# A change to a kernel

A Trainium2 kernel in Tile. Each change is traced through the code before it is run; then its result is given, and at the end why.

## The inputs

The reference program's inputs, by name, type and shape:

~~~text
x: float32 [8, 2048, 256]
adj: int32 [2048, 2048]
L0_gnn_Wq: float32 [256, 256]
L0_gnn_bq: float32 [256]
L0_gnn_Wk: float32 [256, 256]
L0_gnn_bk: float32 [256]
L0_gnn_Wv: float32 [256, 256]
L0_gnn_bv: float32 [256]
L0_gnn_Wo: float32 [256, 256]
L0_gnn_bo: float32 [256]
L0_gnn_gamma: float32 [256]
L0_gnn_beta: float32 [256]
L1_gnn_W: float32 [256, 256]
L1_gnn_a: float32 [128]
~~~

## The kernel

This version passes the check below. Parts that the changes do not touch are left out, as marked.

~~~python
from contextlib import ExitStack
import concourse.bass as bass
import concourse.tile as tile
from concourse import mybir
from concourse.masks import make_identity
from concourse._compat import with_exitstack
F32 = mybir.dt.float32
BF16 = mybir.dt.bfloat16
I32 = mybir.dt.int32
FP8 = mybir.dt.float8e5
AF = mybir.ActivationFunctionType
ALU = mybir.AluOpType
PSUM = bass.MemoryType.PSUM
P = 128
EPS = 1e-5
GONE = -float(2**53)
NEG_MAX = -3.0e38
EDGE = 80.0
FULL = 57344.0
def bcast(ap, axis, n):
    ap = ap.unsqueeze(axis)
    shape = list(ap.shape)
    shape[axis] = n
    return ap.broadcast_to(shape)
def mean_rstd(nc, small, mv, n, tag):
    rstd = small.tile([P, n], F32, tag=tag, name=tag)
    nc.vector.tensor_scalar(rstd, mv[:, :, 1], EPS, None, ALU.add)
    nc.scalar.activation(rstd, rstd, AF.Sqrt)
    nc.vector.reciprocal(rstd, rstd)
    return rstd
def row_stats(nc, small, mv, row):
    st = small.tile([P, 6], F32, tag="st", name="st")
    nc.vector.bn_stats(st, row)
    nc.vector.bn_aggr(mv, st)
# ... lines 35 to 37 left out
):
    nc = tc.nc
    B, N, F = x.shape
    H = 4
    DH = F // H
    QB = 512
    HALF = 2 * QB
    NQB = N // QB
    NKT = N // P
    NCH = N // 256
    NT = QB // P
    FC = F // P
    const = ctx.enter_context(tc.tile_pool(name="const_l", bufs=1))
    big = ctx.enter_context(tc.tile_pool(name="big", bufs=2))
    small = ctx.enter_context(tc.tile_pool(name="small", bufs=2))
    ctx.enter_context(tc.manual_schedule())
    first_layer = ctx.enter_context(ExitStack())
    weights_of = first_layer.enter_context(tc.tile_pool(name="first_e", bufs=10))
    psum = first_layer.enter_context(tc.tile_pool(name="first_psum", bufs=1, space=PSUM))
    rest = []
    def pair(dtype=F32):
        n = QB if dtype == F32 else 2 * QB
        return psum.tile([P, 2, n], dtype, tag="big", name="big", bufs=3)
    def banks(name):
        return [psum.tile([P, QB], F32, tag=f"both{k}", name=name) for k in range(2)]
    def aux(dtype=F32):
        return rest[0] if rest else pair(dtype)[:, 0, :]
    def heads_tile(name, tag, bufs=2):
        return big.tile([P, 2, QB], F32, tag=tag, name=name, bufs=bufs)
    def load(rows, blk):
        xb = big.tile([P, NT, F], F32, tag="x", name="x", bufs=3)
        nc.sync.dma_start(xb, rows[blk * QB : (blk + 1) * QB, :].rearrange("(t p) f -> p t f", p=P))
        return xb
    def ahead(rows):
        coming = load(rows, 0)
        for blk in range(NQB):
            xb = coming
            if blk + 1 < NQB:
                coming = load(rows, blk + 1)
            yield xb
    power = const.tile([P, 1], F32, tag="power", name="power")
    nc.vector.memset(power, -0.5)
    def norms():
        rstd = small.tile([P, NKT], F32, tag="rstd", name="rstd", bufs=3)
        off = small.tile([P, NKT], F32, tag="off", name="off", bufs=3)
        return rstd, off
    def roots(mv, rstd, off, of):
        nc.gpsimd.tensor_scalar(rstd[:, of], mv[:, of, 1], EPS, None, ALU.add)
        nc.gpsimd.tensor_tensor(rstd[:, of], rstd[:, of], power.broadcast_to([P, of.stop - of.start]), ALU.pow)
        nc.gpsimd.tensor_scalar(off[:, of], mv[:, of, 0], -1.0, None, ALU.mult)
        nc.gpsimd.tensor_tensor(off[:, of], off[:, of], rstd[:, of], ALU.mult)
    def normal(xb, blk, two, norm):
        rstd, off = norm
        hs = []
        for t in (2 * two, 2 * two + 1):
            n = blk * NT + t
            h = big.tile([P, F], F32, tag="h", name="h", bufs=3)
            nc.scalar.activation(
                h, xb[:, t, :], AF.Relu, scale=rstd[:, n : n + 1], bias=off[:, n : n + 1]
            )
            hs.append(h)
        return hs
    def narrow(to, lhsT, rhs, start, stop, columns=range(0, P, 32)):
        for j, n in enumerate(columns):
            nc.tensor.matmul(
                to[32 * j : 32 * j + 32], lhsT[:, n : n + 32], rhs, start=start, stop=stop
            )
    def mixed(t):
        return [256 * c + 64 * t + r for c in range(2) for r in (0, 32)]
    def flip(to, tile):
        nc.tensor.transpose(to, tile, ident)
    def turn(hs, two, hT):
        ps = aux().rearrange("p (t c r) -> p c t r", t=2, c=FC)
        for u in range(2):
            for c in range(FC):
                flip(ps[:, c, u, :], hs[u][:, c * P : (c + 1) * P])
        nc.scalar.copy(
            hT[:, :, two * 256 : (two + 1) * 256].rearrange("p c (t r) -> p c t r", t=2), ps
        )
# ... lines 117 to 121 left out
                narrow(
                    ps[:, u, :],
                    hT[:, ic, :],
                    rhs[:, ic, :],
                    start=(ic == 0),
                    stop=(ic == FC - 1),
                    columns=mixed(t),
                )
        return ps
    aside = []
    quiet = []
    here = [-3]
    def later(k=1):
        n = here[0]
        while here[0] < n + k:
            yield False
    def tick():
        moved = False
        for steps_of in list(quiet):
            got = next(steps_of, quiet)
            if got is quiet:
                quiet.remove(steps_of)
            moved = moved or got is not False
        return moved
    def advance(all_of=True, mask_first=False):
        moved = all_of and tick()
        for steps_of in sorted(aside, key=lambda steps_of: mask_first and steps_of is not all_limits):
            got = next(steps_of, aside)
            if got is aside:
                aside.remove(steps_of)
            moved = moved or got is not False
            if got is None:
                if here[0] < 0:
                    aside.append(aside.pop(aside.index(steps_of)))
                break
        return moved
    def drain(until=lambda: False):
        while not until() and advance():
            pass
    limit = const.tile([P, NQB, NKT, QB], FP8, tag="limit", name="limit")
    below = const.tile([P, NQB, 2 * NT], I32, tag="below", name="below")
    made = []
    identb = const.tile([P, P], BF16, tag="identb", name="identb")
    nc.vector.tensor_copy(identb, ident)
    ones = const.tile([P, 32], F32, tag="ones", name="ones")
    nc.vector.memset(ones, 1.0)
    adj_in = [big.tile([P, 1024], I32, tag="kv", name="adj_in", bufs=12) for _ in range(3)]
    masks = big.tile([P, 2, 1024], BF16, tag="kv", name="masks", bufs=12)
    def in_tiles(keys, t):
        return keys.rearrange("p (c t r) -> p t c r", c=2, t=NT)[:, t]
    def limits():
        parts = [(qb, t, half) for qb in range(NQB) for t in range(NT) for half in range(2)]
        def fetch(k):
            qb, t, half = parts[k]
            q0 = qb * QB + t * P
            raw = adj_in[k % 3]
            nc.sync.dma_start(raw, adj[q0 : q0 + P, half * 1024 : (half + 1) * 1024])
            return raw
        def cast(k):
            m = masks[:, k % 2, :]
            nc.scalar.copy(
                m.rearrange("p (b t c r) -> p b c t r", b=2, t=NT, c=2),
                raws[k].rearrange("p (b c t r) -> p b c t r", b=2, c=2, t=NT),
            )
            qb, t, half = parts[k]
            nc.vector.tensor_reduce(
                below[:, qb, 2 * t + half : 2 * t + half + 1], raws[k], mybir.AxisListType.X, ALU.min
            )
            return m
# ... lines 191 to 194 left out
        for k, (qb, t, half) in enumerate(parts):
            if k + 3 < len(parts):
                raws.append(fetch(k + 3))
            ps = aux(BF16).rearrange("p (k q) -> p k q", q=P)
# ... lines 199 to 203 left out
            )
            if k + 1 < len(parts):
                m = cast(k + 1)
            if (t, half) == (NT - 1, 1):
                made.append(qb)
            yield
            while here[0] < 0 and made:
                yield False
    qkv, norm_of = {}, {}
    TURN = (3, NCH + 3, 2 * NCH + 3, 3 * NCH + 3)
    ITEMS = {
        "k": (5, NCH + 5, 2 * NCH + 7, 3 * NCH + 5),
        "v": (7, NCH + 7, 3 * NCH + 1, 3 * NCH + 7),
        "q": (9, NCH + 9, 2 * NCH + 5, 4 * NCH + 1),
    }
    def first_of(b):
        return (b - 1) * NQB * NCH
    def block(b, blk, xb, turned, qs, ks, vs):
        def due(slot):
            while b and here[0] < first_of(b) + slot:
                yield False
        rows, hT = [], None
        for two in range(NT // 2):
            yield from due(TURN[blk] - 1 + two)
            rows.append(normal(xb, blk, two, norm_of[b]))
            yield two == 0
            yield from due(TURN[blk] + two)
            if two == 0:
                hT = big.tile([P, FC, QB], F32, tag="hT", name="hT", bufs=1)
            turn(rows.pop(), two, hT)
            yield
        turned.append(blk)
        while b == 1 and len(made) < NQB:
            yield False
        for name in ("qkv" if blk == 2 else "kvq"):
            if name == "v":
                yield from due(ITEMS[name][blk])
                r = big.tile([P, NT, F], F32, tag="kv", name="v", bufs=12)
# ... lines 242 to 249 left out
            if name == "q":
                r = big.tile([P, FC, QB], F32, tag="q", name="qT", bufs=4)
            else:
                r = big.tile([P, FC, QB], F32, tag="kv", name="kT", bufs=12)
            for oc in range(FC):
# ... lines 255 to 267 left out
                if oc == FC - 1:
                    (qs if name == "q" else ks).append(r)
                yield
    def batch(b):
        qkv[b] = ([], [], [])
        rstd, off = norm_of[b] = norms()
        mv = small.tile([P, NKT, 2], F32, tag="mv", name="mv", bufs=1)
        ready, turned = [], []
        def slot():
            n = here[0]
            while b and here[0] < n + 1:
                yield False
        def statistics():
            for blk in range(NQB):
                while (
                    here[0] < first_of(b) + TURN[blk] - 5 or len(turned) < blk
                    if b > 1
                    else blk > len(turned) + 1
                ):
                    yield False
                xb = load(x[b], blk)
                yield True
                for two in range(NT // 2):
                    yield from slot()
                    for t in (2 * two, 2 * two + 1):
                        row_stats(nc, small, mv[:, blk * NT + t, :], xb[:, t, :])
                roots(mv, rstd, off, slice(blk * NT, (blk + 1) * NT))
                yield from slot()
                ready.append(xb)
        quiet.append(statistics())
        for blk in range(NQB):
            while len(ready) <= blk:
                yield False
            yield from block(b, blk, ready[blk], turned, *qkv[b])
# ... lines 302 to 305 left out
    PART = {"q": 0.5 / EDGE, "k": 1.0}
    wT = {}
    for name, w in (("q", Wq), ("k", Wk), ("v", Wv), ("o", Wo)):
        raw = big.tile([P, FC, F], F32, tag=f"c{len(wT) % 2}", name="w_raw", bufs=1)
        nc.sync.dma_start(raw, w.rearrange("(c p) f -> p c f", p=P))
        if name == "k":
            next(all_limits)
        wT[name] = const.tile([P, FC, F], F32, tag=f"w{name}", name=f"w{name}")
# ... lines 314 to 321 left out
    for name, v in (("q", bq), ("k", bk)):
        bcol[name] = const.tile([P, FC], F32, tag=f"b{name}", name=f"b{name}")
        nc.sync.dma_start(bcol[name], v.rearrange("(c p) -> p c", p=P))
    nc.scalar.mul(bcol["q"], bcol["q"], PART["q"])
    brow = {}
    for name, v in (("o", bo), ("gamma", gamma), ("beta", beta)):
        brow[name] = const.tile([P, F], F32, tag=f"r{name}", name=f"r{name}")
        nc.sync.dma_start(brow[name], v.partition_broadcast(P))
    bv_col = small.tile([P, 2], F32, tag="bv", name="bv", bufs=1)
    nc.sync.dma_start(bv_col, bv.rearrange("(s p) -> p s", p=P))
    spread_bv = big.tile([P, 2, P], F32, tag="h", name="spread_bv", bufs=3)
    nc.vector.tensor_copy(spread_bv, bcast(bv_col, 2, P))
    def bias():
        ps = aux()[:, :F]
        for s in range(2):
            nc.tensor.matmul(
                ps, spread_bv[:, s, :], wT["o"][:, s, :], start=(s == 0), stop=(s == 1)
            )
        nc.vector.scalar_tensor_tensor(brow["o"], ps, float(NCH), brow["o"], ALU.mult, ALU.add)
        yield
    both_of = const.tile([P, 32], F32, tag="both_of", name="both_of")
# ... lines 343 to 345 left out
    def scores(qb, blk, t, hp, qs, ks):
        ps = pair()
        for c in range(2):
            for hh in range(2):
                own = slice(hh * DH, (hh + 1) * DH)
                keys = 256 * c + 64 * t
                nc.tensor.matmul(
                    ps[64 * c : 64 * c + 64, hh, :],
                    ks[blk][own, hp, keys : keys + 64],
                    qs[qb][own, hp, :],
                    start=True,
                    stop=True,
                )
        e = weights_of.tile([P, 2, QB], F32, tag="E", name="E")
        nc.vector.scalar_tensor_tensor(
            e, ps, -0.5, bcast(limit[:, qb, NT * blk + t, :], 1, 2), ALU.max, ALU.min
        )
        return e
    def exponential(e):
        nc.scalar.activation(e, e, AF.Exp, scale=0.25 * EDGE)
    def weigh(hp, t, e, v, both):
        for hh in range(2):
            mine = slice((2 * hp + hh) * DH, (2 * hp + hh + 1) * DH)
            for c in range(2):
                own = slice(64 * c, 64 * c + 64)
                nc.tensor.matmul(
                    both[c][64 * hh : 64 * hh + 64, :],
                    v[own, t, mine],
                    e[own, hh, :],
                    start=(t == 0),
                    stop=(t == NT - 1),
                )
    def add_up(added, sums):
        for hh in range(2):
            for half in range(2):
                n = 2 * hh + half
                nc.tensor.matmul(
                    sums[32 * n : 32 * n + 32, :],
                    both_of,
                    added[:, hh, half * 256 : (half + 1) * 256],
                    start=True,
                    stop=True,
                )
    def divide(sums):
        s = big.tile([P, 256], F32, tag="s", name="s", bufs=1)
        nc.scalar.copy(s, sums)
        got = small.tile([P, 16], F32, tag="sum", name="sum")
        nc.sync.dma_start(got, s[0:P:16, :].rearrange("n (j i) -> n j i", i=16))
        return got
    def spread(got):
        nc.vector.reciprocal(got, got)
        held = dram.tile([8, 256], F32, tag="inv", name="inv", bufs=3)
        nc.sync.dma_start(held.rearrange("n (j i) -> (n j) i", i=16), got)
        r = big.tile([P, 2, 2, 256], F32, tag="c0", name="r", bufs=1)
        for hh in range(2):
            nc.sync.dma_start(
                r[64 * hh : 64 * hh + 64].rearrange("p n c q -> p (n c q)"),
                held[4 * hh : 4 * hh + 4, :].rearrange("n q -> (n q)").partition_broadcast(64),
            )
        return r
    def accumulate(acc, both, r, first):
        for c in range(2):
            new = first and c == 0
            ours = both[c].rearrange("p (n q) -> p n q", n=2)
            to = acc.rearrange("p (n q) -> p n q", n=2) if new else ours
            nc.vector.tensor_tensor(to, ours, r[:, :, c, :], ALU.mult)
            if not new:
                nc.vector.tensor_tensor(acc, both[c], acc, ALU.add)
    def finish(b, qb, acc):
        n = here[0]
        rstd, off = norm_of[b]
        made_o = []
        def until(k):
            while here[0] < n + k:
                yield False
        def output():
            yield from until(4)
            while not made_o:
                yield False
            (o,) = made_o
            for two in range(NT // 2):
                yield from until(4 + two)
                ps = aux().rearrange("p (t f) -> p t f", t=2)
                for u in range(2):
                    t = 2 * two + u
                    for part in range(2):
                        narrow(
                            ps[:, u, :],
                            acc[:, part, t * P : (t + 1) * P],
                            wT["o"][:, part, :],
                            start=(part == 0),
                            stop=(part == 1),
                        )
                mine = o[:, 2 * two : 2 * two + 2, :]
                nc.vector.tensor_tensor(mine, mine, ps, ALU.add)
                if two == 1:
                    nc.gpsimd.tensor_tensor(o, o, bcast(brow["o"], 1, NT), ALU.add)
                    made_o.append(None)
                yield True
        def rest_of():
            yield from until(1)
            xb = load(x[b], qb)
            yield True
            yield from until(2)
            o = big.tile([P, NT, F], F32, tag="o", name="o")
            for t in range(NT):
                i = qb * NT + t
                nc.scalar.activation(
                    o[:, t, :], xb[:, t, :], AF.Relu,
                    scale=rstd[:, i : i + 1], bias=off[:, i : i + 1],
                )
            made_o.append(o)
            yield True
            while len(made_o) < 2:
                yield False
            mv = small.tile([P, NT, 2], F32, tag="mv2", name="mv2")
            for two in range(NT // 2):
                yield from until(6 + two)
                for t in (2 * two, 2 * two + 1):
                    row_stats(nc, small, mv[:, t, :], o[:, t, :])
            rstd2 = small.tile([P, NT], F32, tag="rstd2", name="rstd2")
            off2 = small.tile([P, NT], F32, tag="off2", name="off2")
            roots(mv, rstd2, off2, slice(0, NT))
            yield from until(8)
            for t in range(NT):
                nc.scalar.activation(
                    o[:, t, :], o[:, t, :], AF.Identity,
                    scale=rstd2[:, t : t + 1], bias=off2[:, t : t + 1],
                )
            for k in range(3):
                if k == 2:
                    yield from until(9)
                    xb = load(x[b], qb)
                    yield True
                yield from until((8, 9, 11)[k])
                more = (bcast(brow["gamma"], 1, NT), bcast(brow["beta"], 1, NT), xb)[k]
                nc.gpsimd.tensor_tensor(o, o, more, ALU.add if k else ALU.mult)
                yield True
            nc.gpsimd.dma_start(
                x1[b][qb * QB : (qb + 1) * QB, :].rearrange("(t p) f -> p t f", p=P), o
            )
            for two in range(NT // 2):
                yield from until(12 + two)
                for t in (2 * two, 2 * two + 1):
                    row_stats(nc, small, moments[:, b, qb * NT + t, :], o[:, t, :])
                yield True
            roots(moments[:, b], *norm_at(b), slice(qb * NT, (qb + 1) * NT))
            yield True
        quiet.append(rest_of())
        aside.insert(0, output())
    shared, following, near = {}, {}, []
    moments = const.tile([P, B, NKT, 2], F32, tag="moments", name="moments")
    least = const.tile([P, B, H], F32, tag="least", name="least")
    spans = const.tile([P, B, 2 * H], F32, tag="spans", name="spans")
    def norm_at(b):
        return moments[:, b, :, 1], moments[:, b, :, 0]
    def sources_of(W, a):
        w = const.tile([P, FC, F], F32, tag="wq", name="w")
        nc.sync.dma_start(w, W.rearrange("(c p) f -> p c f", p=P))
        room = big.tile([P, 4, H, DH], F32, tag="c1", name="room", bufs=1)
        a_sb = room[:, 0, :2, :]
        nc.sync.dma_start(a_sb, a.rearrange("(s d) -> s d", s=2).partition_broadcast(P))
        yield from later(2)
        wa = const.tile([P, FC, 32], F32, tag="wa", name="wa")
        nc.gpsimd.memset(wa, 0.0)
        for ic in range(FC):
            for s in range(2):
                prod = room[:, 1 + s]
                nc.gpsimd.tensor_tensor(
                    prod, w[:, ic, :].rearrange("p (h d) -> p h d", h=H), bcast(a_sb[:, s, :], 1, H), ALU.mult
                )
                yield from later()
                nc.vector.tensor_reduce(
                    wa[:, ic, H * s : H * s + H], prod, mybir.AxisListType.X, ALU.add
                )
        shared["w"], shared["wa"] = w, wa
    def sources(held, h, **place):
        es = []
        for half in range(2):
            e = big.tile([P, HALF], F32, name="es", **place)
            nc.sync.dma_start(
                e,
                held[h, 2 * half : 2 * half + 2]
                .rearrange("b c t r -> (b c t r)")
                .partition_broadcast(P),
            )
            es.append(e)
        return es
    at = [0]
    EVEN = (26, 28, 36, 42, 50, 52, 58, 60), (82, 87, 96, 98, 103, 110, 112, 120)
    PACE = {
# ... lines 537 to 540 left out
    def preparation(b):
        TURNS, SIDES = PACE.get(b, EVEN)
        def pace(n):
            while (
                at[0] < max(b - 2, 0) * H * NKT + n
                if b
                else here[0] < (B - 1) * NQB * NCH + n
            ):
                yield False
        norm = norm_at(b)
        er = const.tile([P, NQB, P], F32, tag="wv", name="er")
        hTs = []
        coming = ahead(x1[b])
        for blk in range(NQB):
            if b == 0:
                yield from pace(TURNS[2 * blk] - 3)
                xb = load(x1[b], blk)
            else:
                xb = next(coming)
            if b == 0:
                yield from later(2)
            elif blk == 0:
                yield True
            hT = big.tile([P, FC, QB], F32, tag="kv", name="hT1", bufs=12)
            for two in range(NT // 2):
                yield from pace(TURNS[2 * blk + two] - (2 if b else 1))
                hs = normal(xb, blk, two, norm)
                yield two == 0
                yield from pace(TURNS[2 * blk + two])
                turn(hs, two, hT)
                yield
            yield from pace(TURNS[2 * blk + 1] + (2 if b else 1))
            while "wa" not in shared:
                yield False
            w, wa = shared["w"], shared["wa"]
# ... lines 576 to 588 left out
        ends = small.tile([P, 2], F32, tag="ends", name="ends")
        nc.vector.tensor_reduce(ends[:, 0:1], er, mybir.AxisListType.XY, ALU.max)
        nc.vector.tensor_reduce(ends[:, 1:2], er, mybir.AxisListType.XY, ALU.min)
        held = dram.tile([2 * H, NQB, 2, NT, P // 2], F32, tag=f"er{b}", name=f"er{b}")
        for t in range(NT):
            nc.sync.dma_start(
                held[:, :, :, t, :],
                er[32 * t : 32 * t + 2 * H, :, :].rearrange("h b (c r) -> h b c r", c=2),
            )
        bounds = dram.tile([P, 2], F32, tag=f"ends{b}", name=f"ends{b}")
        nc.sync.dma_start(bounds, ends)
        yield from pace(TURNS[-1] + 6) if b else later()
        gm = big.tile([P, P, 2], F32, tag="h", name="gm", bufs=3)
        nc.sync.dma_start(
            gm.rearrange("p k s -> p (k s)"), bounds.rearrange("k s -> (k s)").partition_broadcast(P)
        )
# ... lines 605 to 608 left out
        top = small.tile([P, 2 * H], F32, tag="top", name="top")
        low = small.tile([P, 2 * H], F32, tag="bottom", name="bottom")
# ... lines 611 to 613 left out
        off_s = small.tile([P, H], F32, tag="off_s", name="off_s")
        nc.scalar.activation(off_s, top[:, :H], AF.Copy, scale=-0.8)
        off_d = small.tile([P, H], F32, tag="off_d", name="off_d")
# ... lines 617 to 621 left out
        for blk in range(NQB):
            flip(ps[:, blk, :], er[:, blk, :])
        ed = ps.rearrange("p b (c k) -> p (b c) k", k=32)[:, :, H : 2 * H]
        far = small.tile([P, NKT, H], F32, tag="far", name="far")
        nc.vector.scalar_tensor_tensor(far, ed, -0.8, bcast(off_s, 1, NKT), ALU.mult, ALU.add)
        logs = small.tile([P, NKT // 2, 2, H], F32, tag="logs", name="logs", bufs=1)
# ... lines 628 to 631 left out
        quot = small.tile([P, NKT // 2, H], F32, tag="quot", name="quot")
        nc.gpsimd.tensor_tensor(quot, logs[:, :, 0, :], logs[:, :, 1, :], ALU.subtract)
        nc.scalar.activation(far, far, AF.Exp)
        share = small.tile([P, NKT // 2, 2, H], F32, tag="share", name="share")
# ... lines 636 to 639 left out
        if b == 0:
            following[0] = sources(held, 0, tag="q", bufs=4)
        qn = []
        flat = share.rearrange("p n s h -> p (n s) h")
        shared[b] = qn, held, off_s, far, quot, flat
        for blk in range(NQB):
            q = big.tile([P, NT, F], F32, tag="kv", name="qn", bufs=12)
            for two in range(2):
# ... lines 648 to 658 left out
                if two == 1:
                    qn.append(q)
                yield True if b else None
    def fill_pair(qb, two):
        mine = limit[:, qb, 2 * two : 2 * two + 2, :]
        nc.scalar.activation(mine, mine, AF.Relu, scale=2.0 * FULL, saturate=False)
    def fill(qb):
        while here[0] < (B - 1) * NQB * NCH + qb * NCH + NCH - 1:
            yield False
        for two in range(NKT // 2):
            fill_pair(qb, two)
            yield True
    def last_batch():
        yield from batch(B - 1)
        aside.append(sources_of(W, a))
        yield from preparation(0)
    steps = [(b, qb, c) for b in range(B) for qb in range(NQB) for c in range(NCH)]
    aside += [first_batch, all_limits]
    for _ in range(6):
        advance()
    aside.append(bias())
    accs = {}
    def prepared(step):
        b, qb, c = step
        blk, hp = divmod(c, 2)
        drain(lambda: qb in made and b in qkv and len(qkv[b][1]) > blk and len(qkv[b][0]) > qb)
        qs, ks, _ = qkv[b]
        for t in range(NT):
            e = scores(qb, blk, t, hp, qs, ks)
            exponential(e)
            yield e
    def added(tiles):
        total = heads_tile("add", "add")
        nc.gpsimd.tensor_tensor(total, tiles[0], tiles[1], ALU.add)
        for e in tiles[2:]:
            nc.gpsimd.tensor_tensor(total, total, e, ALU.add)
        return total
    weights, totals, r = {}, {}, None
    ORDER = [(kind, int(t)) for kind, t in "S0 C0 S1 S2 S3 C1 C2 C3".split()]
    for n in range(-2, len(steps)):
        here[0] = n
        if n >= 0:
            b, qb, c = steps[n]
            blk, hp = divmod(c, 2)
            if n == 0:
                aside.sort(key=lambda steps_of: steps_of is all_limits)
            b1 = 1 if n == 1 else b + 2 if (qb, c) == (NQB - 1, NCH - 2) else B
            if b1 < B:
                aside.append(batch(b1) if b1 + 1 < B else last_batch())
            if b == B - 1 and c == NCH - 2 and qb < NQB - 1:
                aside.append(fill(qb))
            drain(lambda: len(qkv[b][2]) > blk)
            both = banks("both")
            v = qkv[b][2][blk]
        coming = prepared(steps[n + 2]) if n + 2 < len(steps) else iter(())
        weights[n + 2] = []
        for kind, t in ORDER:
            if kind == "S":
                weights[n + 2] += [e for e in (next(coming, None),) if e is not None]
            elif n >= 0:
                weigh(hp, t, weights[n][t], v, both)
        weights.pop(n, None)
        inside = -1 <= n < len(steps) - 1
        if inside:
            sums = pair()[:, 0, :256]
            add_up(totals.pop(n + 1), sums)
            got = divide(sums)
        if n + 2 < len(steps):
            totals[n + 2] = added(weights[n + 2])
        if n >= 0:
            tick()
            if c == 0:
                accs[qb] = heads_tile("acc", "acc")
            accumulate(accs[qb][:, hp, :], both, r, blk == 0)
            if c == NCH - 1:
                finish(b, qb, accs[qb])
        if inside:
            r = spread(got)
        advance(n < 0)
        advance(n < 0, mask_first=0 <= n < NCH)
    inverse_most = const.tile([P, 4 * B], F32, tag="most", name="most")
    def nears(near, es, h, off_s):
        for half in range(2):
            nc.scalar.activation(
                near[:, 2 * half : 2 * half + 2, :].rearrange("p b q -> p (b q)"),
                es[half], AF.Exp, scale=0.8, bias=off_s[:, h : h + 1],
            )
    def clipped(jt, h, near, far):
        e = second_e.tile([P, NQB, QB], F32, tag="e", name="e")
        nc.vector.scalar_tensor_tensor(
            e, near, far[:, jt, h : h + 1], limit[:, :, jt, :], ALU.max, ALU.min
        )
        return e
    def weigh_rows(jt, h, e, qn, acc):
        for part in range(2):
            own = slice(h * DH + 32 * part, h * DH + 32 * part + 32)
            for blk in range(NQB):
                nc.tensor.matmul(
                    acc[part][32 * blk : 32 * blk + 32, :],
                    qn[jt // NT][:, jt % NT, own],
                    e[:, blk, :],
                    start=(jt == 0),
                    stop=(jt == NKT - 1),
                )
    def add_up_rows(jt, blocks, for_sums, den, first, last):
        for blk in range(NQB):
            nc.tensor.matmul(
                den[32 * blk : 32 * blk + 32, :],
                for_sums[:, jt, :],
                blocks[blk],
                start=first,
                stop=last,
            )
    dens = const.tile([P, 2, 32], F32, tag="identb", name="dens")
    nc.gpsimd.memset(dens, 1.0)
    def columns(rows, to, h, of=slice(0, NKT)):
        for blk in range(NQB):
            block = to[blk * QB : (blk + 1) * QB, h * DH : (h + 1) * DH]
            yield (
                rows[32 * blk : 32 * blk + 32, of, :],
                block.rearrange("(j r) d -> r j d", r=32)[:, of, :],
            )
    bad = small.tile([P, 4], F32, tag="bad", name="bad", bufs=1)
    worst = small.tile([P, 4], F32, tag="worst", name="worst", bufs=1)
    BOUNDS = (60.0, ALU.is_gt), (-12.0, ALU.is_lt), (1e26, ALU.is_gt), (0.0, ALU.is_lt)
    def exceeds(k):
        bound, op = BOUNDS[k]
        nc.vector.tensor_scalar(bad[:, k : k + 1], worst[:, k : k + 1], bound, None, op)
    def last_ending(k, acc, den):
        b, h = passes[k]
        xs = big.tile([P, NKT, DH], F32, tag="acc", name="xh")
        for mine, theirs in columns(xs, x1[b], h):
            nc.sync.dma_start(mine, theirs)
        nc.vector.tensor_reduce(worst[:, 0:1], spans, mybir.AxisListType.XY, ALU.max)
        nc.vector.tensor_reduce(worst[:, 1:2], least, mybir.AxisListType.XY, ALU.min)
        lowest = small.tile([P, 1], I32, tag="lowest", name="lowest", bufs=1)
# ... lines 795 to 799 left out
        z = big.tile([P, NKT, 2, 32], F32, tag="add", name="z")
        for part in range(2):
            nc.vector.transpose(z[:, :, part, :], acc[part].rearrange("p (j r) -> p j r", r=32))
        dT = big.tile([P, NKT, 32], F32, tag="hT", name="cT", bufs=1)
# ... lines 804 to 807 left out
        low = big.tile([P, NKT, DH], F32, tag="add", name="low")
        halves = [slice(half * (NKT // 2), (half + 1) * (NKT // 2)) for half in range(2)]
        flat = [[i[:, of, :].rearrange("p n d -> p (n d)") for i in (xs, low)] for of in halves]
        zs = [z[:, of, :, :].rearrange("p n s d -> p (n s d)") for of in halves]
# ... lines 812 to 823 left out
        total = small.tile([1, 1], F32, tag="total", name="total", bufs=1)
        nc.vector.tensor_reduce(total, ps[:1, :4], mybir.AxisListType.X, ALU.add)
        nc.vector.tensor_scalar(verdict, total, 0.0, None, ALU.is_gt)
        for of, (xh, lh), zh in zip(halves, flat, zs):
            nc.vector.scalar_tensor_tensor(lh, zh, 0.0, lh, ALU.max, ALU.add)
            nc.vector.scalar_tensor_tensor(xh, xh, -1.0, lh, ALU.add, ALU.add)
            for n, (mine, theirs) in enumerate(columns(xs, out[b], h, of)):
                (nc.scalar if n % 2 else nc.sync).dma_start(theirs, mine)
        yield
    ENDS = (13, 13, 21, 22, 23, 24)
    LATE = {1: (8, 8, 9, 11, 15, 15)}
    def ending(k, cT, dT):
        b, h = passes[k]
        def due(n):
            times = LATE.get(len(passes) - 1 - k, ENDS)
            while k + 1 < len(passes) and at[0] < (k + 1) * NKT + times[n]:
                yield False
        for blk in range(NQB):
            nc.sync.dma_start(
                dens[32 * blk : 32 * blk + NKT, 0, :],
                dT[32 * blk : 32 * blk + 1, :].rearrange("o (j r) -> o j r", r=32),
# ... lines 845 to 852 left out
        z = big.tile([P, NKT, 2, 32], F32, tag="c0", name="z", bufs=1)
# ... lines 854 to 858 left out
        xs = big.tile([P, NKT, DH], F32, tag="acc", name="xh")
        for mine, theirs in columns(xs, x1[b], h):
            nc.sync.dma_start(mine, theirs)
        low = big.tile([P, NKT, DH], F32, tag="c1", name="low", bufs=1)
        parts = []
        for half in range(2):
            of = slice(half * (NKT // 2), (half + 1) * (NKT // 2))
            xh, lh = (i[:, of, :].rearrange("p n d -> p (n d)") for i in (xs, low))
            zh = z[:, of, :, :].rearrange("p n s d -> p (n s d)")
# ... lines 868 to 881 left out
        for mine, theirs in columns(xs, out[b], h):
            nc.sync.dma_start(theirs, mine)
    LAG = 2
    SINGLE = (3, NKT // 2 - 1)
    first_layer.close()
    second_e = ctx.enter_context(tc.tile_pool(name="second_e", bufs=5))
    psum = ctx.enter_context(tc.tile_pool(name="second_psum", bufs=1, space=PSUM))
    near = psum.tile([P, NQB, QB], F32, tag="near", name="near")
    rest.append(psum.tile([P, QB], F32, tag="rest", name="rest"))
    den = psum.tile([P, QB], F32, tag="den", name="den")
    passes = [(b, h) for b in range(B) for h in range(H)]
    rounds = [(k, jt) for k in range(len(passes)) for jt in range(NKT)]
    drain(lambda: 0 in shared and len(shared[0][0]) == NQB)
    def begun(k, jt):
        b, h = passes[k]
        if k == 0 and jt % 2 == 0:
            fill_pair(NQB - 1, jt // 2)
        if jt == 0:
            nears(near, following.pop(k), h, shared[b][2])
        return clipped(jt, h, near, shared[b][3])
    def scaled(k, jt, e):
        b, h = passes[k]
        ts = []
        for half in range(2):
            t = heads_tile("t", "q", 4)
            nc.scalar.activation(
                t, e[:, 2 * half : 2 * half + 2, :], AF.Copy,
                scale=shared[b][4][:, jt // 2, h : h + 1],
            )
            ts.append(t)
        return ts
    ready = [begun(*rounds[0]), begun(*rounds[1])]
    due, acc = [], None
    ts = scaled(0, 0, ready[0])
    for s, (k, jt) in enumerate(rounds):
        here[0] = len(steps) + s // 4
        at[0] = s
        b, h = passes[k]
        qn, held, off_s, far, quot, share = shared[b]
        if s + 2 < len(rounds):
            ready.append(begun(*rounds[s + 2]))
        now = ready.pop(0)
        if jt == 1:
            for_sums = big.tile([P, NKT, 32], F32, tag="sr"[k % 2], name="for_sums", bufs=1)
            nc.scalar.copy(for_sums, bcast(share[:, :, h], 2, 32))
        if jt == 0:
            drain(lambda: len(qn) == NQB)
            acc = banks("acc1")
            if k == 0:
                aside.append(preparation(1))
        if (k, jt) == (2, 6) or jt == 6 and h == 1 and 0 < b < B - 2:
            aside.append(preparation(b + 2))
        if jt == 2 and k + 1 < len(passes):
            b1, h1 = passes[k + 1]
            drain(lambda: b1 in shared)
# ... lines 937 to 939 left out
        if m in SINGLE:
            due.append((s, jt, [now[:, blk, :] for blk in range(NQB)]))
        elif jt % 2 == 0:
            if jt:
                ts = scaled(k, jt, now)
        else:
            for half in range(2):
                nc.gpsimd.tensor_tensor(
                    ts[half], ts[half], now[:, 2 * half : 2 * half + 2, :], ALU.add
                )
            due.append((s + LAG, jt, [ts[blk // 2][:, blk % 2, :] for blk in range(NQB)]))
        if s == len(rounds) - 5:
            last = last_ending(k, acc, den)
            next(last)
        if s == len(rounds) - 1:
            next(last)
        elif jt == NKT - 1:
            cT = big.tile([P, 2, QB], F32, tag="hT", name="cT", bufs=1)
# ... lines 958 to 964 left out
        if jt == NKT - 1 and s + 1 < len(rounds):
            dT = const.tile([P, QB], F32, tag="wk", name="dT")
# ... lines 967 to 973 left out
def gat_layer(ctx, tc, x1, adj, W, a, out, ident):
    nc = tc.nc
    B, N, F = out.shape
    H = 4
    D = F // H
    BLK = 512
    NB = N // BLK
    NT = BLK // P
    NI = N // P
    FC = F // P
    const = ctx.enter_context(tc.tile_pool(name="a_const", bufs=1))
    rows = ctx.enter_context(tc.tile_pool(name="a_rows", bufs=5))
    wide = ctx.enter_context(tc.tile_pool(name="a_wide", bufs=3))
    work = ctx.enter_context(tc.tile_pool(name="a_work", bufs=2))
    small = ctx.enter_context(tc.tile_pool(name="a_small", bufs=4))
    ps_big = ctx.enter_context(tc.tile_pool(name="a_ps_big", bufs=2, space=PSUM))
    ps_pj = ctx.enter_context(tc.tile_pool(name="a_ps_pj", bufs=1, space=PSUM))
    ps_o = ctx.enter_context(tc.tile_pool(name="a_ps_o", bufs=2, space=PSUM))
    def load_x(b, blk):
        xb = rows.tile([P, NT, F], F32, tag="x", name="x")
        nc.sync.dma_start(
            xb, x1[b][blk * BLK : (blk + 1) * BLK, :].rearrange("(t p) f -> p t f", p=P)
        )
        return xb
    first = [load_x(0, blk) for blk in range(NB)]
    w_sb = const.tile([P, FC, F], F32, tag="w", name="w")
    nc.sync.dma_start(w_sb, W.rearrange("(c p) f -> p c f", p=P))
    a_src = const.tile([P, 2], F32, tag="a_src", name="a_src")
    nc.vector.memset(a_src, 0.0)
    a_col = const.tile([P, 1], F32, tag="a_col", name="a_col")
    for hh in range(2):
        own = slice(hh * D, (hh + 1) * D)
        nc.sync.dma_start(a_src[own, hh : hh + 1], a[:D].unsqueeze(1))
        nc.sync.dma_start(a_col[own, :], a[D:].unsqueeze(1))
    a_dst = const.tile([P, P], F32, tag="a_dst", name="a_dst")
    nc.vector.tensor_copy(a_dst, a_col.broadcast_to([P, P]))
    mask = []
    for i in range(NI):
        raw = wide.tile([P, N], I32, tag="wide", name="adj_in")
        nc.sync.dma_start(raw, adj[i * P : (i + 1) * P, :])
        m = const.tile([P, N], BF16, tag=f"mask{i}", name=f"mask{i}")
        nc.vector.tensor_scalar(m, raw, 0.0, GONE, ALU.is_le, ALU.mult)
        mask.append(m)
    def pj():
        return ps_pj.tile([P, 1024], F32, tag="pj", name="pj")
    def project(xb):
        mv = small.tile([P, NT, 2], F32, tag="mv", name="mv", bufs=2)
        for t in range(NT):
            row_stats(nc, small, mv[:, t, :], xb[:, t, :])
        rstd = mean_rstd(nc, small, mv, NT, "rstd")
        ps = pj().rearrange("p (c f) -> p c f", c=2)
        for t in range(NT):
            h = work.tile([P, F], F32, tag="h", name="h")
            nc.vector.tensor_scalar(h, xb[:, t, :], mv[:, t, 0:1], 0.0, ALU.subtract, ALU.max)
            nc.scalar.activation(h, h, AF.Copy, scale=rstd[:, t : t + 1])
            for c in range(FC):
# ... lines 1030 to 1032 left out
        hT = work.tile([P, FC, BLK], F32, tag="hT", name="hT", bufs=1)
# ... lines 1034 to 1044 left out
        qn = rows.tile([P, NT, F], F32, tag="qn", name="qn", bufs=7)
# ... lines 1046 to 1056 left out
        qT = rows.tile([P, FC, BLK], F32, tag="qT", name="qT", bufs=4)
# ... lines 1058 to 1068 left out
        es = small.tile([P, NT, H], F32, tag="es", name="es", bufs=8)
        nc.vector.tensor_scalar(es, ps, 0.8, None, ALU.mult)
        return xb, qn, qT, es
    def destinations(h, blocks):
        own = slice((h % 2) * D, (h % 2 + 1) * D)
        ed = work.tile([P, N], F32, tag="ed", name="ed")
        ed02 = work.tile([P, N], F32, tag="ed02", name="ed02")
        for two in range(NB // 2):
            ps = pj()
            for k in range(2):
# ... lines 1079 to 1084 left out
                )
            cols = slice(two * 1024, (two + 1) * 1024)
            nc.vector.tensor_copy(ed[:, cols], ps)
            nc.scalar.activation(ed02[:, cols], ps, AF.Copy, scale=0.2)
        return ed, ed02
    def attend(h, i, ed, ed02, blocks):
        es = blocks[i // NT][3]
        e = wide.tile([P, N], F32, tag="wide", name="e")
        nc.vector.scalar_tensor_tensor(
            e, ed, es[:, i % NT, h : h + 1], ed02, ALU.add, ALU.max
        )
        top = small.tile([P, 1], F32, tag="top", name="top")
        nc.vector.tensor_tensor_reduce(
            e, e, mask[i], 1.0, NEG_MAX, ALU.add, ALU.max, top
        )
        nc.vector.tensor_scalar(top, top, -1.0, None, ALU.mult)
        return e, top
    def exponentials(e, top):
        den = small.tile([P, 1], F32, tag="den", name="den")
        nc.scalar.activation(e, e, AF.Exp, bias=top, accum_out=den)
        return den
    def turn(e):
        eT = []
        for half in range(2):
            ps = ps_big.tile([P, 8, P], F32, tag="eT", name="eT_ps")
            for k in range(8):
                j = half * 8 + k
                nc.tensor.transpose(ps[:, k, :], e[:, j * P : (j + 1) * P], ident)
            t = wide.tile([P, 8, P], F32, tag="eT", name="eT")
            nc.scalar.copy(t, ps)
            eT.append(t)
        return eT
    def weigh(h, eT, blocks):
        ps = ps_o.tile([P, D], F32, tag="o", name="o_ps")
        for j in range(NI):
            nc.tensor.matmul(
                ps,
                eT[j // 8][:, j % 8, :],
                blocks[j // NT][1][:, j % NT, h * D : (h + 1) * D],
                start=(j == 0),
                stop=(j == NI - 1),
            )
        return ps
    def finish(b, h, i, ps, den, blocks):
        r = small.tile([P, 1], F32, tag="r", name="r")
        nc.vector.reciprocal(r, den)
        lo = small.tile([P, D], F32, tag="lo", name="lo", bufs=2)
        hi = small.tile([P, D], F32, tag="hi", name="hi", bufs=2)
        nc.vector.tensor_scalar(lo, ps, r, 0.0, ALU.mult, ALU.min)
        nc.vector.tensor_scalar(hi, ps, r, 0.0, ALU.mult, ALU.max)
        nc.scalar.activation(lo, lo, AF.Exp)
        nc.gpsimd.tensor_scalar(lo, lo, -1.0, None, ALU.add)
        nc.gpsimd.tensor_tensor(hi, hi, lo, ALU.add)
        xb = blocks[i // NT][0]
        mine = xb[:, i % NT, h * D : (h + 1) * D]
        nc.gpsimd.tensor_tensor(mine, mine, hi, ALU.add)
        if h == H - 1 and i % NT == NT - 1:
            blk = i // NT
            nc.gpsimd.dma_start(
                out[b, blk * BLK : (blk + 1) * BLK, :].rearrange("(t p) f -> p t f", p=P), xb
            )
    blocks = [project(xb) for xb in first]
    steps = [(h, i) for h in range(H) for i in range(NI)]
    last = len(steps) - 1
    for b in range(B):
        eds = {0: destinations(0, blocks)}
        e, top = attend(*steps[0], *eds[0], blocks)
        den = exponentials(e, top)
        weighed = None
        following = []
        for n, (h, i) in enumerate(steps):
            if n < last:
                h1, i1 = steps[n + 1]
                e1, top1 = attend(h1, i1, *eds[h1], blocks)
            eT = turn(e)
# ... lines 1160 to 1178 left out
):
    nc = tc.nc
    B, N, F = x.shape
    const = ctx.enter_context(tc.tile_pool(name="const", bufs=1))
    dram = ctx.enter_context(tc.tile_pool(name="dram", bufs=1, space=bass.MemoryType.DRAM))
    ident = const.tile([P, P], F32, tag="ident", name="ident")
    make_identity(nc, ident)
    x1 = [dram.tile([N, F], F32, tag=f"x1_{b}", name=f"x1_{b}") for b in range(B)]
    verdict = const.tile([1, 1], I32, tag="verdict", name="verdict")
# ... lines 1188 to 1192 left out
_INS = [
# ... lines 1194 to 1196 left out
_OUTS = [((8, 2048, 256), "float32")]
def kernel(**inputs):
# ... lines 1199 to 1205 left out
    for name in _INS:
        v = _np.ascontiguousarray(inputs[name])
        arrays[f"in_{name}_dram"] = v
        args.append(
            nc.dram_tensor(
# ... lines 1211 to 1213 left out
    for i, (shape, dtype) in enumerate(_OUTS):
        dt = _mybir.dt.from_np(_np.dtype(dtype))
        args.append(nc.dram_tensor(f"out_{i}_dram", shape, dt, kind="ExternalOutput").ap())
# ... lines 1217 to 1219 left out
    got = tuple(r.results[0][f"out_{i}_dram"] for i in range(len(_OUTS)))
    return got[0]
~~~

## The check

Each version is built for the chip and then run in the instruction-level simulator with its race detector on. The run must end, and the outputs must be finite and agree with the reference within bounds. A version can fail by a data race, a semaphore race, a deadlock, NaN or inf, wrong values, a read of memory that it has not written, or a refusal by the build. The simulator fills memory that was never written with NaN and refuses most reads of bytes that still belong to an earlier tile. Tile gives a tile its slot at its first write; tiles of one tag take their slots in the order in which the code first writes them, while other ready work may be reordered; a deadlock over slots is found when the kernel is built. The race detector takes semaphore waits and drains, with what follows from them, as order. Queue order serves between TensorE's matmuls and transposes, except in the row-tile case below; on another engine it does not order a compute instruction's write after an earlier compute instruction's read, whatever the distance. It also counts as data races, when nothing orders them, two engines on one PSUM bank and 32-partition quadrant, reads included; two matmuls from different row tiles of one tiling mode into one bank and quadrant; and two Pool instructions in which different Q7 cores both read or both write the same 16 partitions, the cores being counted from each operand's start partition. A wait on an engine's compute instruction covers its earlier compute instructions. Most reads of SBUF or PSUM bytes last written under another tensor's name are refused, padding included.

## Change 1, to the kernel above

~~~diff
--- before.py
+++ after.py
@@ -64,10 +64,16 @@
         return rest[0] if rest else pair(dtype)[:, 0, :]
     def heads_tile(name, tag, bufs=2):
         return big.tile([P, 2, QB], F32, tag=tag, name=name, bufs=bufs)
+    loads = []
     def load(rows, blk):
         xb = big.tile([P, NT, F], F32, tag="x", name="x", bufs=3)
-        nc.sync.dma_start(xb, rows[blk * QB : (blk + 1) * QB, :].rearrange("(t p) f -> p t f", p=P))
+        loads.append((xb, rows[blk * QB : (blk + 1) * QB, :].rearrange("(t p) f -> p t f", p=P)))
+        if here[0] < 0 or here[0] >= len(steps) - 1:
+            fetch_all()
         return xb
+    def fetch_all():
+        while loads:
+            nc.sync.dma_start(*loads.pop(0))
     def ahead(rows):
         coming = load(rows, 0)
         for blk in range(NQB):
@@ -131,6 +137,7 @@
     aside = []
     quiet = []
     here = [-3]
+    steps = [(b, qb, c) for b in range(B) for qb in range(NQB) for c in range(NCH)]
     def later(k=1):
         n = here[0]
         while here[0] < n + k:
@@ -392,10 +399,12 @@
         got = small.tile([P, 16], F32, tag="sum", name="sum")
         nc.sync.dma_start(got, s[0:P:16, :].rearrange("n (j i) -> n j i", i=16))
         return got
-    def spread(got):
+    def invert(got):
         nc.vector.reciprocal(got, got)
         held = dram.tile([8, 256], F32, tag="inv", name="inv", bufs=3)
         nc.sync.dma_start(held.rearrange("n (j i) -> (n j) i", i=16), got)
+        return held
+    def spread(held):
         r = big.tile([P, 2, 2, 256], F32, tag="c0", name="r", bufs=1)
         for hh in range(2):
             nc.sync.dma_start(
@@ -672,7 +681,6 @@
         yield from batch(B - 1)
         aside.append(sources_of(W, a))
         yield from preparation(0)
-    steps = [(b, qb, c) for b in range(B) for qb in range(NQB) for c in range(NCH)]
     aside += [first_batch, all_limits]
     for _ in range(6):
         advance()
@@ -685,8 +693,9 @@
         qs, ks, _ = qkv[b]
         for t in range(NT):
             e = scores(qb, blk, t, hp, qs, ks)
+            yield e
             exponential(e)
-            yield e
+            yield None
     def added(tiles):
         total = heads_tile("add", "add")
         nc.gpsimd.tensor_tensor(total, tiles[0], tiles[1], ALU.add)
@@ -694,7 +703,7 @@
             nc.gpsimd.tensor_tensor(total, total, e, ALU.add)
         return total
     weights, totals, r = {}, {}, None
-    ORDER = [(kind, int(t)) for kind, t in "S0 C0 S1 S2 S3 C1 C2 C3".split()]
+    ORDER = [(kind, int(t)) for kind, t in "S0 E0 S1 E1 C0 S2 E2 C1 S3 A0 E3 C2 C3".split()]
     for n in range(-2, len(steps)):
         here[0] = n
         if n >= 0:
@@ -711,18 +720,20 @@
             both = banks("both")
             v = qkv[b][2][blk]
         coming = prepared(steps[n + 2]) if n + 2 < len(steps) else iter(())
+        inside = -1 <= n < len(steps) - 1
         weights[n + 2] = []
         for kind, t in ORDER:
-            if kind == "S":
+            if kind in "SE":
                 weights[n + 2] += [e for e in (next(coming, None),) if e is not None]
+            elif kind == "A":
+                if inside:
+                    sums = pair()[:, 0, :256]
+                    add_up(totals.pop(n + 1), sums)
+                    got = divide(sums)
             elif n >= 0:
                 weigh(hp, t, weights[n][t], v, both)
         weights.pop(n, None)
-        inside = -1 <= n < len(steps) - 1
-        if inside:
-            sums = pair()[:, 0, :256]
-            add_up(totals.pop(n + 1), sums)
-            got = divide(sums)
+        held = invert(got) if inside else None
         if n + 2 < len(steps):
             totals[n + 2] = added(weights[n + 2])
         if n >= 0:
@@ -733,7 +744,8 @@
             if c == NCH - 1:
                 finish(b, qb, accs[qb])
         if inside:
-            r = spread(got)
+            r = spread(held)
+        fetch_all()
         advance(n < 0)
         advance(n < 0, mask_first=0 <= n < NCH)
     inverse_most = const.tile([P, 4 * B], F32, tag="most", name="most")
~~~

### Trace

1. The hunks, in order.
- `load` now queues `(xb, source)` in `loads` and issues the `nc.sync.dma_start` at once only if `here[0] < 0 or here[0] >= len(steps) - 1`; otherwise `fetch_all` issues it. Touches tag "x" (bufs=3, [P, 4, 256] fp32).
- `steps` is defined earlier, with the same value.
- `spread` is split into `invert` (reciprocal, write of DRAM tile `held`, tag "inv", bufs=3) and `spread` (tile `r`, tag "c0", bufs=1).
- The old `steps` line is removed.
- `prepared` yields `e` after `scores`, then runs `exponential(e)` and yields None. Touches tag "E" (bufs=10).
- `ORDER` gains E0 to E3 and A0.
- Main loop: `inside` is computed earlier; `add_up` and `divide` move to A0 (PSUM tag "big", bufs=3; tags "s", "sum"); `invert` runs before `added`; `fetch_all()` runs before the two `advance` calls.

2. Constants. N = 2048, F = 256, B = 8 give NQB = 4, NCH = 8, NT = 4, and `len(steps)` = 8·4·8 = 256. Loads are deferred for `here[0]` from 0 to 254. `here` and `steps` are both bound before the first `load` is called, so the names resolve there.

3. When is a deferred load issued? A load made in `tick()` of trip n is issued by `fetch_all()` of the same trip. In trips n >= 0, `advance(n < 0)` has `all_of` False, so `all_of and tick()` does not tick. A load made by an `aside` generator in those two calls, or in a `drain` of trip n+1, waits for `fetch_all()` of trip n+1. Can a reader of `xb` be traced before its DMA? Each caller whose load can be deferred is taken in turn.

4. `rest_of`, first load. `finish` is called at trip n; `until(1)` releases at `here` = n+1. After `load` comes `yield True`, then `until(2)`, so the activations on `xb` are traced at `here` >= n+2. `fetch_all()` of trip n+1 lies between, whether the load came from `tick` or from a `drain`, since both precede it in the trip. The second load follows `until(9)`; its reader follows `until((8, 9, 11)[k])` with k = 2, that is n+11. For the last call, n = 255, both loads fall at `here` >= 256 and are immediate. For n = 247 the first load is at 248 (deferred, issued in 248) and the second at 256 or later (immediate). Both readers follow their writer.

5. `statistics`, b >= 1. After `load` and `yield True` comes `slot()`, which takes `n = here[0]` at the resumption and waits for `here[0] >= n + 1`. A load at `here` = m resumes at m or later, so `row_stats` is traced at m+1 or later, after `fetch_all()` of trip m. As a `quiet` generator it never runs between `fetch_all()` and the end of a trip n >= 0.

6. `statistics`, b = 0. `slot()` has `while b and ...`, so it does not wait. A load deferred here could be read at the next tick. Are all four loads made while `here[0] < 0`? The gate is `blk > len(turned) + 1`: block 3 is loaded on the first tick after `turned` holds two entries. `prepared(steps[n + 2])` drains until `len(qkv[b][1]) > blk`. Trip -2 runs step 0 (blk 0), trip -1 runs step 1 (blk 0), trip 0 runs step 2 (blk 1, needs `ks[1]`). So the drains alone force only block 0 before trip 0.

7. Counting the advances for batch 0. One `block` has about 4 yields for the rows and 5 or more for k, v, q; part of it is left out. Before trip 0 there are 6 `advance()` calls, the drain at -2, and two advances in each of trips -2 and -1. The drain at -2 also requires `qb in made`, that is 8 parts of `limits`, each ending in a None yield. While `here[0] < 0` a None yield rotates `aside`, so `first_batch`, `all_limits` and `bias` alternate. About 8 None yields of `first_batch` accompany the 8 parts, plus the True yields, which do not break. Block 0 gives None yields for: turn 0, normal 1, turn 1, k twice, v (count left out, at least 1), q twice, about 8 to 9. The drain ends when both `made` and `qs[0]` are ready, about at the end of block 0.

8. After that drain. Once `made` is non-empty `limits` yields False while `here[0] < 0`, so the four advances of trips -2 and -1 go to `first_batch`. Block 1 runs: advance 1 traces normal 0 (True; one `next` per generator per advance), advance 2 turn 0, advance 3 normal 1, advance 4 turn 1 and its `yield`. `turned.append(blk)` follows that `yield`, so it runs on a fifth advance. On this count `turned` holds one entry at the end of trip -1, and block 3 is not yet loaded. The count is exact only if block 0 ends with the drain; the number of yields in the v branch is left out. If `made` is the later condition, block 1 is further on.

9. Which condition is later? `next(all_limits)` is called once during the weight loads. In the six first advances there is a False yield of `first_batch`, during which `limits` still advances. `bias` takes one turn. So `limits` is ahead, `made` fills first, and the drain ends at the `qs.append(r)` yield of block 0. Step 8 then holds: even if `turned.append(1)` came in the last advance of trip -1, that advance ticks before it runs `aside`, and the load of block 3 would still fall at `here` = 0.

10. Trip 0. `drain(lambda: len(qkv[b][2]) > blk)` is met at once. At S0 the drain in `prepared` needs `ks[1]`, and calls `advance()` with `all_of` True. Advance 1: tick finds `3 > 1 + 1`, yields False; `first_batch`, sorted first at n == 0, appends 1 to `turned` and traces k, oc 0. Advance 2: tick finds `3 > 2 + 1` false, so `load(x[0], 3)` is called at `here` = 0 and deferred; k, oc 1 appends `ks[1]` and the drain ends. Then the trip's own `tick()` resumes `statistics`: `slot()` passes, and `row_stats(..., xb[:, t, :])` is traced on VectorE. `fetch_all()` comes only later in the trip. The read of `xb` is traced before any write of it. If the load slipped to the trip's own `tick()` instead, `fetch_all()` would precede the next tick and the fault would vanish; that takes a shift of one advance in the count.

11. Remaining places. `preparation(0)` loads, then `later(2)` waits for `here` >= n+2, which covers `fetch_all()` of trip n+1. Tag "E": scores S0 and S1 bring the live count to 8 + 2 = 10 before C0, and S2 and S3 follow C0 and C1, so 10 slots suffice. `added` is traced after E3. `sums` takes the slot of S1's tile, whose reader was traced earlier. `held` is written in `invert` before `spread` reads it.

12. Weighing. The changes to `ORDER`, `invert` and the PSUM rotation close on the printed lines. The one fault found is step 10: `bn_stats` on block 3 of batch 0 is traced ahead of its deferred DMA, so it reads a tile with no writer. It rests on a count of yields with a margin of one advance, and part of `block` is left out. A refusal by the build is possible, but the forecast is a read of memory not yet written under that tile's name.

Verdict before the run: it reads memory that it has not written, or goes out of bounds (chance of passing: 36 in 100).

### Result

The version read memory that it had not written, or went out of bounds.

~~~text
RuntimeError: Attempt to read data for sbuf tensor x_560 (id: 81) accessed memory that's potentially conflicting with
  - x_106 (line 69, id: 20)
~~~

## Trying a fix

Step 10 found it: x_560 fits block 3 of batch 0, read by row_stats before its deferred DMA, while the bytes remain those of x_106, likely block 0, three loads earlier. Line 69 is load's tile call. Only batch 0 skips slot's wait, so its loads must be issued at once.

~~~diff
--- before.py
+++ after.py
@@ -294,4 +294,6 @@
                     yield False
                 xb = load(x[b], blk)
+                if b == 0:
+                    fetch_all()
                 yield True
                 for two in range(NT // 2):
~~~

The DMA of each batch 0 block is now traced inside the same resumption as its load, ahead of any row_stats, as before the change. Later batches keep the deferral, which slot, until(11) and later(2) cover. No tile or slot is added. What remains is a second fault in the new ORDER, which ran little or not at all before the stop, or a rest_of reader reached late in the same trip as its load. Chance of passing: 77 in 100.

The patched version passed the check.

The run confirms that issuing the batch-0 load at once is enough for the check; it was not run on a chip. It cures the fault by putting the DMA ahead of its reader again, and gives up the deferral of any load that `statistics` of batch 0 makes from trip 0 on, likely block 3 alone. The patch leaves the loads of `rest_of` and `preparation(0)` as they were, batch 0's included, and it is `until(2)`, not `until(11)`, that covers the first load of `rest_of`. A `fetch_all()` before the main loop's `tick()` would also cover step 10's order, untested. The run does not confirm which block it was.

## Why change 1 failed

The rule comes from the check: for most reads, a tile may be read only after a write under its own name, and Tile can order a reader only after a DMA already traced. Before the change `load` issued the DMA before returning `xb`, so every reader followed its writer. A chip would be harmed too: by the code, `rstd` and `off` for that block would come from bytes that the load has not yet been ordered to fill (not run).

The trace in hindsight. Steps 6 and 10 decided it: the missing wait for b = 0, and the place of `tick()` before `fetch_all()`. Step 7 is false in two items. It counts normal 1 among the None yields of block 0, but `yield two == 0` yields False for `two` = 1, so its count is one too high. A False yield neither breaks nor rotates `aside`, and the slip did not change the verdict. Step 7 also sets about 8 None yields of `first_batch` beside the 8 parts; fewer accompany them, since one part runs in an advance where `first_batch` yields False. Step 9 allows for this. Steps 7 to 9 rested on left-out lines of `block` and `limits`: the yields of the v branch, and which condition ends the drain. The last sentence of step 10 is false: the drain of trip 0 ends only at `ks[1]`, which is appended at least one advance after `turned.append(1)`, and the tick of that advance makes the load if it is not yet made. So no shift of the count moves the load to the trip's own `tick()`; the fault would vanish only if the load fell two advances earlier, at `here[0] < 0`. The result and the pass of the patched version with `if b == 0` bear out the order of step 10, and the result settles step 12's doubt about a refusal by the build. The block number stays unconfirmed by the message.

To carry over. When a DMA is moved from the call that returns a tile to a later flush, check every caller for a traced read between the call and the flush. Look first at waits that a condition such as `while b and ...` switches off for the first batch.
